# A change to a kernel

A Trainium2 kernel in raw Bass. Each change is traced through the code before it is run; then its result is given, and at the end why.

## The inputs

From the reference program:

~~~python
kernel_name = 'mk_dlrm_tower_d1_rec_r8_031a1e'
~~~

The reference program's inputs, by name, type and shape:

~~~text
dense_ctx: float32 [1024, 16]
ids: int32 [1024, 16]
tbl_0: float32 [1000, 256]
tbl_1: float32 [1250, 256]
tbl_2: float32 [1250, 256]
tbl_3: float32 [1000, 256]
tbl_4: float32 [1000, 256]
tbl_5: float32 [1000, 256]
tbl_6: float32 [1250, 256]
tbl_7: float32 [12500, 256]
tbl_8: float32 [1000, 256]
tbl_9: float32 [1250, 256]
tbl_10: float32 [12500, 256]
tbl_11: float32 [1250, 256]
tbl_12: float32 [12500, 256]
tbl_13: float32 [12500, 256]
tbl_14: float32 [12500, 256]
tbl_15: float32 [12500, 256]
W_top1: float32 [64, 512]
b_top1: float32 [512]
W_top2: float32 [512, 256]
b_top2: float32 [256]
W_top3: float32 [256, 1]
L0_rec_Ws: float32 [3, 16, 256]
L0_rec_bs: float32 [3, 16]
~~~

## The kernel

This version passes the check below.

~~~python
from contextlib import ExitStack
import concourse.bass as bass
from concourse import mybir
ALU = mybir.AluOpType
ACT = mybir.ActivationFunctionType
F32 = mybir.dt.float32
I32 = mybir.dt.int32
AX_X = mybir.AxisListType.X
P = 128
B = 1024
F = 16
E = 256
HALVES = E // P
FE = HALVES * P
TILES = B // P
STEPS = F // 2
LAYERS = 3
CTX = 16
H_IN = LAYERS * F + CTX
H1 = 512
H2 = 256
MAIN = [4 * j for j in range(STEPS)]
RING = sum(MAIN[:STEPS - 1])
SLOT = [sum(MAIN[:j]) if j < STEPS - 1 else MAIN[1] + MAIN[2] for j in range(STEPS)]
GROUP = 4
GROUP_SLOT = [SLOT[j] + GROUP * i for j in range(STEPS) for i in range(MAIN[j] // GROUP)]
ROUNDS = len(GROUP_SLOT) // 4
ROUND_STEP = [min(j for j in range(STEPS) if sum(MAIN[:j + 1]) >= 4 * GROUP * (r + 1)) for r in range(ROUNDS)]
DIAG_ROUND = ROUNDS - 2
ODD_ROUND = ROUNDS + 1
N_ROUND = ROUNDS + 2
BANKS = 5
BANK_OF_PRODUCTS = [(0, 0), (0, 1), (1, 0), (1, 1), (2, 0), (2, 1), (3, 1)]
BANK_ROUND = [1, 3, 6, 7, ODD_ROUND]
BANK_COLS = [GROUP * P] * 4 + [2 * P]
SUM_SLOTS = sum(BANK_COLS) // P
POOL_G_FIRST = [0] * STEPS
POOL_G = [0, 0, 1, 1, 2, 2, 3, 2]
POOL_G_LAST = [0, 1, 2, 3, 3, 4, 4, 4]
GATHERED_AT = [[], [], [0], [1, 2], [3], [4], [], [5, 6, 7]]
N_DVE = STEPS
N_POOL = sum(g > 0 for g in POOL_G)
XBANKS = 4
ACC_OF_BANK = [0, 1, 1, 0, 1]
ACC_OF_PT = 0
SETUP_STEPS = 10
SHARED = 6
def pool_features(t):
    if isinstance(t, int) and t in (0, TILES - 1):
        return POOL_G_LAST if t else POOL_G_FIRST
    return POOL_G
def pool_count(t, j):
    if isinstance(t, int) and t == 0:
        return 0
    return N_POOL * (t - 1) + sum(g > 0 for g in pool_features(t)[:j + 1])
def place(r):
    return r if r < DIAG_ROUND else r + 1
def rounds_of(slots):
    return [i // 4 for i, first in enumerate(GROUP_SLOT) if any(first <= s < first + GROUP for s in slots)]
def last_round(slots, before=ROUNDS):
    return place(max(r for r in rounds_of(slots) if r < before))
def build(nc, dense_ctx, ids, tables, W_top1, b_top1, W_top2, b_top2, W_top3, Ws, bs, out):
    with ExitStack() as ctx:
        def sb(name, shape, dt=F32):
            return ctx.enter_context(nc.sbuf_tensor(name, shape, dt))
        def ps(name, shape, dt=F32):
            return ctx.enter_context(nc.psum_tensor(name, shape, dt))
        def sem(name):
            return ctx.enter_context(nc.semaphore(name))
        idx = sb("idx", [P, 2, F], I32)
        rows = sb("rows", [P, F, E])
        xt = sb("xt", [P, 2, F, FE])
        prod = sb("prod", [P, RING, FE])
        diag = sb("diag", [P, F, FE])
        odd = sb("odd", [P, STEPS, FE])
        relu0 = sb("relu0", [P, SUM_SLOTS, P])
        pt = sb("pt", [P, GROUP * P])
        y = sb("y", [P, 2, F // 4, F // 2, 4 * F])
        h = sb("h", [P, 2, P])
        ident = sb("ident", [P, P])
        fold = sb("fold", [P, 2 * F])
        z0_part = sb("z0_part", [P, P])
        second = sb("second", [P, 1])
        w_rows = sb("w_rows", [LAYERS * F, E])
        w0 = sb("w0", [P, HALVES, 2, 2 * F])
        w0_half = sb("w0_half", [P, HALVES, 2 * F])
        w12 = sb("w12", [P, HALVES, 2 * F])
        bias_all = sb("bias_all", [P, LAYERS * F])
        bias_masked = sb("bias_masked", [P, F])
        bias0 = sb("bias0", [P, 1])
        bias0_2nd = sb("bias0_2nd", [P, 1])
        bias_bank = sb("bias_bank", [P, 3])
        vec_rows = sb("vec_rows", [8, P])
        vec = sb("vec", [P, 8])
        w1 = sb("w1", [H_IN, H1])
        w2 = sb("w2", [P, H1 // P, H2])
        h_t = sb("h_t", [H_IN, P])
        hid1 = sb("hid1", [P, H1 // P, P])
        hid2 = sb("hid2", [P, H2 // P, P])
        score = sb("score", [1, B])
        x_ps = [ps(f"x_ps{i}", [P, 2, FE]) for i in range(XBANKS)]
        acc = [ps(f"acc{i}", [P, GROUP * P]) for i in range(2)]
        p_ps = ps("p_ps", [P, F // 4, 2, F, 4])
        mlp = ps("mlp", [P, H1])
        late_banks = [bank[:, :, :].rearrange("p f e -> p (f e)") for bank in x_ps[1:4]]
        idx_loaded = [sem(f"idx_loaded{i}") for i in range(2)]
        ctx_loaded = [sem(f"ctx_loaded{i}") for i in range(2)]
        weights_loaded = sem("weights_loaded")
        rows_landed = [sem(f"rows_landed{j}") for j in range(STEPS)]
        zeroed = sem("zeroed")
        ident_ready = sem("ident_ready")
        setup_turned = sem("setup_turned")
        setup_copied = sem("setup_copied")
        setup_step = sem("setup_step")
        turned = sem("turned")
        copied = sem("copied")
        squared = sem("squared")
        dve_mult = sem("dve_mult")
        pool_mult = sem("pool_mult")
        odd_mult = sem("odd_mult")
        rounds_done = sem("rounds_done")
        projected = sem("projected")
        relued = sem("relued")
        pt_copied = sem("pt_copied")
        z0_summed = sem("z0_summed")
        z0_copied = sem("z0_copied")
        z0_folded = sem("z0_folded")
        z0_ready = sem("z0_ready")
        p_ready = sem("p_ready")
        y_ready = sem("y_ready")
        y_summed = sem("y_summed")
        y_shared = sem("y_shared")
        h_turned = sem("h_turned")
        h_copied = sem("h_copied")
        hid1_ready = sem("hid1_ready")
        hid1_relued = sem("hid1_relued")
        hid2_ready = sem("hid2_ready")
        hid2_relued = sem("hid2_relued")
        zero_ready = sem("zero_ready")
        score_ready = sem("score_ready")
        score_copied = sem("score_copied")
        out_written = sem("out_written")
        ids_t = ids.rearrange("(t p) f -> t p f", p=P)
        ctx_t = dense_ctx.rearrange("(t p) c -> t p c", p=P)
        def need(eng, semaphore, value):
            if not isinstance(value, int) or value > 0:
                eng.wait_ge(semaphore, value)
        def over_tiles(eng, tile):
            for t in range(3):
                tile(t, t % 2)
            with eng.Fori(0, (TILES - 4) // 2) as pair:
                tile(2 * pair + 3, 1)
                tile(2 * pair + 4, 0)
            tile(TILES - 1, (TILES - 1) % 2)
        def loads(t, parity):
            return 8 * (t - parity) + 16
        def scaled(t, layer, half, i):
            if is_last(t):
                return 4 * t + 3 * (layer - 1) + (3 if half else 2 if i >= F // 4 else 1)
            return 4 * t + 2 * (layer - 1) + half + 1
        def slots_of(j, features, others):
            return [SLOT[j] + 2 * j * f + g for f in features for g in others]
        def free_slots(eng, t, j, slots):
            if j == STEPS - 1:
                eng.wait_ge(rounds_done, N_ROUND * t + last_round(slots, before=ROUNDS - 2) + 1)
            elif not is_first(t):
                eng.wait_ge(rounds_done, N_ROUND * (t - 1) + last_round(slots) + 1)
        def is_first(t):
            return isinstance(t, int) and t == 0
        def is_last(t):
            return isinstance(t, int) and t == TILES - 1
        def exists(t):
            return not isinstance(t, int) or 0 <= t < TILES
        def mlp_bank(t):
            if isinstance(t, int) and t >= TILES - 3:
                return late_banks[t - (TILES - 3)]
            return mlp
        def tower(t, c):
            if is_last(t):
                return (late_banks[2], late_banks[0], acc[0], acc[1])[c][:, 0:P]
            return mlp_bank(t)[:, c * P:(c + 1) * P]
        def chunks(t, n, c):
            return n * t + (c + 1 if is_last(t) else n)
        block = ctx.enter_context(nc.Block())
        @block.sync
        def _(sp):
            sp.dma_start(idx[:, 0, :], ids_t[0]).then_inc(idx_loaded[0], 16)
            sp.dma_start(idx[:, 1, :], ids_t[1]).then_inc(idx_loaded[1], 16)
            sp.dma_start(w_rows[:, :], Ws.rearrange("l o e -> (l o) e")).then_inc(weights_loaded, 16)
            sp.dma_start(vec_rows[0:4, :], b_top1.rearrange("(c p) -> c p", p=P)).then_inc(weights_loaded, 16)
            sp.dma_start(vec_rows[4:6, :], b_top2.rearrange("(c p) -> c p", p=P)).then_inc(weights_loaded, 16)
            sp.dma_start(vec_rows[6:8, :], W_top3.rearrange("(c p) o -> c (p o)", p=P)).then_inc(weights_loaded, 16)
            sp.dma_start(bias_all[:, :], bs.rearrange("l o -> (l o)").partition_broadcast(P)).then_inc(weights_loaded, 16)
            sp.dma_start(w1[:, :], W_top1).then_inc(weights_loaded, 16)
            sp.dma_start(w2[:, :, :], W_top2.rearrange("(c p) n -> p c n", p=P)).then_inc(weights_loaded, 16)
            sp.dma_start(h[:, 0, LAYERS * F:H_IN], ctx_t[0]).then_inc(ctx_loaded[0], 16)
            sp.dma_start(h[:, 1, LAYERS * F:H_IN], ctx_t[1]).then_inc(ctx_loaded[1], 16)
            def load_idx(t, parity):
                sp.wait_ge(turned, STEPS * (t - 1))
                sp.dma_start(idx[:, parity, :], ids_t[t]).then_inc(idx_loaded[parity], 16)
            def load_ctx(t, parity):
                sp.wait_ge(h_turned, t - 1)
                sp.dma_start(h[:, parity, LAYERS * F:H_IN], ctx_t[t]).then_inc(ctx_loaded[parity], 16)
            load_idx(2, 0)
            load_idx(3, 1)
            with sp.Fori(0, TILES // 2 - 2) as pair:
                for parity in range(2):
                    load_idx(2 * pair + 4 + parity, parity)
                    load_ctx(2 * pair + 2 + parity, parity)
            load_ctx(TILES - 2, 0)
            load_ctx(TILES - 1, 1)
            sp.wait_ge(score_copied, TILES)
            sp.dma_start(out.rearrange("b o -> o b"), score[:, :]).then_inc(out_written, 16)
            sp.wait_ge(out_written, 16)
        @block.gpsimd
        def _(pool):
            pool.memset(ident[:, :], 0.0).then_inc(zeroed, 1)
            pool.wait_ge(zeroed, 1)
            pool.affine_select(out=ident[:, :], in_=ident[:, :], compare_op=ALU.not_equal, fill=1.0,
                               base=0, pattern=[[-1, P]], channel_multiplier=1).then_inc(ident_ready, 1)
            def gather(parity, j):
                for f in (2 * j, 2 * j + 1):
                    pool.indirect_dma_start(
                        out=rows[:, f, :], out_offset=None, in_=tables[f],
                        in_offset=bass.IndirectOffsetOnAxis(ap=idx[:, parity, f:f + 1], axis=0),
                    ).then_inc(rows_landed[j], 16)
            def multiply(t, parity, j):
                pool.wait_ge(copied, STEPS * t + j + 1)
                n = pool_features(t)[j]
                free_slots(pool, t, j, slots_of(j, (0, 1), range(n)))
                new_x = xt[:, parity, 2 * j:2 * j + 2, :]
                old_x = xt[:, parity, 0:n, :]
                out_ = prod[:, SLOT[j]:SLOT[j] + MAIN[j], :].rearrange("p (f g) e -> p f g e", f=2)[:, :, 0:n, :]
                if n == 1:
                    pool.tensor_tensor(out_[:, :, 0, :], old_x.to_broadcast([P, 2, FE]), new_x,
                                       ALU.mult).then_inc(pool_mult, 1)
                else:
                    pool.tensor_tensor(out_, old_x.unsqueeze(1).to_broadcast([P, 2, n, FE]),
                                       new_x.unsqueeze(2).to_broadcast([P, 2, n, FE]),
                                       ALU.mult).then_inc(pool_mult, 1)
            def multiply_odd(t, parity):
                pool.wait_ge(copied, STEPS * t + STEPS)
                need(pool, rounds_done, N_ROUND * t)
                by_pair = xt[:, parity, :, :].rearrange("p (j two) e -> p j two e", two=2)
                pool.tensor_tensor(odd[:, :, :], by_pair[:, :, 0, :], by_pair[:, :, 1, :],
                                   ALU.mult).then_inc(odd_mult, 1)
            def tile(t, parity):
                for j in range(STEPS):
                    if j == 2 and exists(t + 1):
                        pool.wait_ge(idx_loaded[1 - parity], loads(t + 1, 1 - parity))
                    if pool_features(t)[j]:
                        multiply(t, parity, j)
                    if j == STEPS - 1 and not is_first(t):
                        multiply_odd(t, parity)
                    if exists(t + 1):
                        for g in GATHERED_AT[j]:
                            if is_first(t):
                                pool.wait_ge(turned, g + 1)
                            gather(1 - parity, g)
                if is_first(t):
                    multiply_odd(t, parity)
            pool.wait_ge(idx_loaded[0], 16)
            for j in range(STEPS):
                gather(0, j)
            over_tiles(pool, tile)
        @block.scalar
        def _(act):
            act.wait_ge(setup_step, 2)
            act.wait_ge(setup_turned, 1)
            for half in range(HALVES):
                turned_w = mlp[:, half * 64:half * 64 + LAYERS * F]
                act.copy(w0[:, half, 0, 0:F], turned_w[:, 0:F])
                act.copy(w0[:, half, 1, F:2 * F], turned_w[:, 0:F])
                act.mul(w0_half[:, half, 0:F], turned_w[:, 0:F], 0.5)
                act.copy(w12[:, half, :], turned_w[:, F:3 * F])
            act.copy(vec[:, :], mlp[:, P:P + 8]).then_inc(setup_copied, 1)
            def features(t, parity, j):
                act.wait_ge(turned, STEPS * t + j + 1)
                if j == 0 and exists(t - 2):
                    act.wait_ge(projected, t - 1)
                    act.wait_ge(odd_mult, t - 1)
                act.copy(xt[:, parity, 2 * j:2 * j + 2, :], x_ps[j % XBANKS][:, :, :]).then_inc(copied, 1)
            def squares(t, parity, q):
                if q == 0:
                    need(act, rounds_done, N_ROUND * (t - 1) + DIAG_ROUND + 1 if exists(t - 1) else 0)
                act.wait_ge(copied, STEPS * t + 2 * q + 2)
                act.activation(diag[:, 4 * q:4 * q + 4, :], xt[:, parity, 4 * q:4 * q + 4, :],
                               ACT.Square).then_inc(squared, 1)
            def relu_bank(t, k):
                act.wait_ge(rounds_done, N_ROUND * t + BANK_ROUND[k] + 1)
                if k == 0 and exists(t - 1):
                    act.wait_ge(z0_summed, t)
                n = BANK_COLS[k] // P
                act.activation(relu0[:, GROUP * k:GROUP * k + n, :].rearrange("p n b -> p (n b)"),
                               acc[ACC_OF_BANK[k]][:, 0:BANK_COLS[k]], ACT.Relu,
                               bias=bias_bank[:, max(k - 2, 0):max(k - 2, 0) + 1], scale=2.0).then_inc(relued, 1)
            def copy_pt(t):
                act.wait_ge(projected, t + 1)
                need(act, p_ready, t)
                act.copy(pt[:, :], acc[ACC_OF_PT][:, :]).then_inc(pt_copied, 1)
            def copy_z0_part(t):
                act.wait_ge(z0_summed, t + 1)
                act.copy(z0_part[:, :], mlp[:, 0:P]).then_inc(z0_copied, 1)
            def copy_z0(t, parity):
                act.wait_ge(z0_folded, t + 1)
                act.wait_ge(ctx_loaded[parity], loads(t, parity))
                act.copy(h[:, parity, 0:F], mlp[:, 0:F]).then_inc(z0_ready, 1)
            def sum_layer(t, parity, layer, half, outputs=F // 2):
                for i in range(outputs):
                    if i == 0 or is_last(t) and half == 0 and i == F // 4:
                        act.wait_ge(y_ready, scaled(t, layer, half, i))
                    o = layer * F + half * (F // 2) + i
                    last = act.activation(y[:, half, :, i, :], y[:, half, :, i, :], ACT.Relu,
                                          bias=bias_all[:, o:o + 1], accum_out=h[:, parity, o:o + 1])
                last.then_inc(y_summed, 1)
            def copy_h(t):
                act.wait_ge(h_turned, t + 1)
                act.copy(h_t[:, :], tower(t, 0)[0:H_IN, :]).then_inc(h_copied, 1)
            def relu_hid1(t):
                for c in range(H1 // P):
                    act.wait_ge(hid1_ready, chunks(t, H1 // P, c))
                    act.activation(hid1[:, c, :], tower(t, c), ACT.Relu,
                                   bias=vec[:, c:c + 1]).then_inc(hid1_relued, 1)
            def relu_hid2(t):
                for c in range(H2 // P):
                    act.wait_ge(hid2_ready, chunks(t, H2 // P, c))
                    act.activation(hid2[:, c, :], tower(t, c), ACT.Relu,
                                   bias=vec[:, 4 + c:5 + c]).then_inc(hid2_relued, 1)
            def copy_score(t):
                act.wait_ge(score_ready, t + 1)
                act.copy(score[:, bass.ts(t, P)], tower(t, 2)[0:1, :]).then_inc(score_copied, 1)
            def tile(t, parity):
                one, two, three = exists(t - 1), exists(t - 2), exists(t - 3)
                other = 1 - parity
                features(t, parity, 3)
                features(t, parity, 4)
                if three:
                    copy_h(t - 3)
                if one:
                    relu_bank(t - 1, 2)
                if two:
                    sum_layer(t - 2, parity, 1, 1)
                features(t, parity, 5)
                if three:
                    relu_hid1(t - 3)
                if one:
                    relu_bank(t - 1, 3)
                features(t, parity, 6)
                if one:
                    relu_bank(t - 1, 4)
                features(t, parity, 7)
                if three:
                    relu_hid2(t - 3)
                squares(t, parity, 0)
                if three:
                    copy_score(t - 3)
                if two:
                    sum_layer(t - 2, parity, 2, 0)
                if exists(t + 1):
                    features(t + 1, other, 0)
                squares(t, parity, 1)
                if one:
                    copy_z0_part(t - 1)
                relu_bank(t, 0)
                if two:
                    sum_layer(t - 2, parity, 2, 1)
                if one:
                    copy_z0(t - 1, other)
                if exists(t + 1):
                    features(t + 1, other, 1)
                copy_pt(t)
                squares(t, parity, 2)
                if exists(t + 1):
                    features(t + 1, other, 2)
                relu_bank(t, 1)
                squares(t, parity, 3)
                if one:
                    sum_layer(t - 1, other, 1, 0)
            def finish(t, parity):
                other = 1 - parity
                relu_bank(t, 2)
                sum_layer(t - 1, other, 1, 1, F // 2 - SHARED)
                copy_h(t - 2)
                relu_bank(t, 3)
                relu_bank(t, 4)
                relu_hid1(t - 2)
                sum_layer(t - 1, other, 2, 0)
                sum_layer(t - 1, other, 2, 1, F // 2 - SHARED)
                relu_hid2(t - 2)
                copy_h(t - 1)
                sum_layer(t, parity, 1, 0)
                sum_layer(t, parity, 1, 1, F // 2 - SHARED)
                copy_score(t - 2)
                relu_hid1(t - 1)
                sum_layer(t, parity, 2, 0)
                relu_hid2(t - 1)
                sum_layer(t, parity, 2, 1, F // 2 - SHARED)
                copy_score(t - 1)
                copy_h(t)
                relu_hid1(t)
                relu_hid2(t)
                copy_score(t)
            for j in range(3):
                features(0, 0, j)
            act.wait_ge(setup_step, SETUP_STEPS)
            over_tiles(act, tile)
            finish(TILES - 1, (TILES - 1) % 2)
        @block.vector
        def _(dve):
            dve.memset(w0[:, :, :, :], 0.0).then_inc(setup_step, 1)
            dve.memset(w0_half[:, :, :], 0.0).then_inc(setup_step, 1)
            dve.memset(h[:, :, H_IN:P], 0.0)
            dve.memset(fold[:, F:2 * F], 0.0)
            steps = [2]
            def link(instruction):
                instruction.then_inc(setup_step, 1)
                steps[0] += 1
                dve.wait_ge(setup_step, steps[0])
            dve.wait_ge(ident_ready, 1)
            dve.wait_ge(weights_loaded, 16 * 7)
            link(dve.tensor_reduce(fold[:, 0:F], ident[:, :].rearrange("p (k o) -> p o k", o=F), AX_X, ALU.add))
            link(dve.tensor_reduce(second[:, :], ident[:, :].rearrange("p (k o) -> p k o", o=2 * F)[:, :, F:2 * F],
                                   mybir.AxisListType.XY, ALU.add))
            link(dve.tensor_tensor(bias_masked[:, :], fold[:, 0:F], bias_all[:, 0:F], ALU.mult))
            link(dve.tensor_reduce(bias0[:, :], bias_masked[:, :], AX_X, ALU.add))
            link(dve.tensor_tensor(bias0_2nd[:, :], bias0[:, :], second[:, :], ALU.mult))
            link(dve.tensor_scalar(bias_bank[:, 0:1], bias0[:, :], 2.0, None, ALU.mult))
            link(dve.tensor_tensor(bias_bank[:, 1:2], bias0[:, :], bias0_2nd[:, :], ALU.add))
            link(dve.scalar_tensor_tensor(out=bias_bank[:, 2:3], in0=bias0_2nd[:, :], scalar=-2.0,
                                          in1=bias_bank[:, 0:1], op0=ALU.mult, op1=ALU.add))
            assert steps[0] == SETUP_STEPS
            def multiply(t, parity, j, feature=None):
                dve.wait_ge(copied, STEPS * t + j + 1)
                g0, g1 = pool_features(t)[j], 2 * j
                free_slots(dve, t, j, slots_of(j, (0, 1) if feature is None else (feature,), range(g0, g1)))
                n = g1 - g0
                out_ = prod[:, SLOT[j]:SLOT[j] + MAIN[j], :].rearrange("p (f g) e -> p f g e", f=2)[:, :, g0:g1, :]
                if feature is None:
                    a = xt[:, parity, g0:g1, :].unsqueeze(1).to_broadcast([P, 2, n, FE])
                    b = x_ps[j % XBANKS][:, :, :].unsqueeze(2).to_broadcast([P, 2, n, FE])
                    dve.tensor_tensor(out_, a, b, ALU.mult).then_inc(dve_mult, 1)
                else:
                    b = x_ps[j % XBANKS][:, feature:feature + 1, :].to_broadcast([P, n, FE])
                    dve.tensor_tensor(out_[:, feature, :, :], xt[:, parity, g0:g1, :], b, ALU.mult).then_inc(dve_mult, 1)
            def copy_z0_part(t):
                dve.wait_ge(z0_summed, t + 1)
                dve.tensor_copy(z0_part[:, :], mlp[:, 0:P]).then_inc(z0_copied, 1)
            def copy_z0(t, parity):
                dve.wait_ge(z0_folded, t + 1)
                dve.wait_ge(ctx_loaded[parity], loads(t, parity))
                dve.tensor_copy(h[:, parity, 0:F], mlp[:, 0:F]).then_inc(z0_ready, 1)
            def scale_layer(t, parity, layer, half):
                if layer == 1 and half == 0:
                    dve.wait_ge(z0_ready, t + 1)
                    dve.wait_ge(p_ready, t + 1)
                if layer == 1:
                    need(dve, y_summed, 4 * t - 1 + half if exists(t - 1) else 0)
                    if half == 1 and is_last(t):
                        dve.wait_ge(y_shared, 2)
                if layer == 2 and half == 0:
                    dve.wait_ge(y_summed, 4 * t + 2)
                    if isinstance(t, int) and t >= TILES - 2:
                        dve.wait_ge(y_shared, 2 * (t - (TILES - 2)) + 1)
                n = F // 4 if is_last(t) and half == 0 else F // 2
                for i in range(0, F // 2, n):
                    o = half * (F // 2) + i
                    a = p_ps[:, :, layer - 1, o:o + n, :].rearrange("p c o i -> p c (o i)")
                    b = h[:, parity, (layer - 1) * F:layer * F]
                    dve.tensor_tensor(y[:, half, :, i:i + n, :].rearrange("p c o (i g) -> p c (o i) g", g=F),
                                      a.unsqueeze(3).to_broadcast([P, F // 4, n * 4, F]),
                                      b.unsqueeze(1).unsqueeze(1).to_broadcast([P, F // 4, n * 4, F]),
                                      ALU.mult).then_inc(y_ready, 1)
            def share_layer(t, parity, layer):
                dve.wait_ge(zero_ready, 1)
                dve.wait_ge(y_ready, scaled(t, layer, 1, F // 2))
                for i in range(F // 2 - SHARED, F // 2):
                    o = layer * F + F // 2 + i
                    last = dve.scalar_tensor_tensor(out=y[:, 1, :, i, :], in0=y[:, 1, :, i, :],
                                                    scalar=bias_all[:, o:o + 1],
                                                    in1=zero.unsqueeze(1).to_broadcast([P, F // 4, 4 * F]),
                                                    op0=ALU.add, op1=ALU.max, accum_out=h[:, parity, o:o + 1])
                last.then_inc(y_shared, 1)
            def tile(t, parity):
                one, two = exists(t - 1), exists(t - 2)
                other = 1 - parity
                if two:
                    scale_layer(t - 2, parity, 1, 1)
                multiply(t, parity, 1)
                multiply(t, parity, 2)
                multiply(t, parity, 3)
                if two:
                    scale_layer(t - 2, parity, 2, 0)
                multiply(t, parity, 4)
                if two:
                    scale_layer(t - 2, parity, 2, 1)
                multiply(t, parity, 5)
                multiply(t, parity, 6)
                if is_last(t):
                    multiply(t, parity, 7, 0)
                if one:
                    scale_layer(t - 1, other, 1, 0)
                if not is_last(t):
                    multiply(t, parity, 7, 0)
                multiply(t, parity, 7, 1)
            def finish(t, parity):
                other = 1 - parity
                dve.memset(zero, 0.0).then_inc(zero_ready, 1)
                scale_layer(t - 1, other, 1, 1)
                share_layer(t - 1, other, 1)
                scale_layer(t - 1, other, 2, 0)
                copy_z0_part(t)
                scale_layer(t - 1, other, 2, 1)
                copy_z0(t, parity)
                share_layer(t - 1, other, 2)
                scale_layer(t, parity, 1, 0)
                scale_layer(t, parity, 1, 1)
                share_layer(t, parity, 1)
                scale_layer(t, parity, 2, 0)
                scale_layer(t, parity, 2, 1)
                share_layer(t, parity, 2)
            zero = x_ps[0][:, 0, 0:1]
            over_tiles(dve, tile)
            finish(TILES - 1, (TILES - 1) % 2)
        @block.tensor
        def _(pe):
            pe.wait_ge(weights_loaded, 16 * 7)
            pe.wait_ge(ident_ready, 1)
            for half in range(HALVES):
                pe.transpose(mlp[:, half * 64:half * 64 + LAYERS * F], w_rows[:, half * P:(half + 1) * P],
                             ident[0:LAYERS * F, 0:LAYERS * F])
            pe.transpose(mlp[:, P:P + 8], vec_rows[:, :], ident[0:8, 0:8]).then_inc(setup_turned, 1)
            def turn(t, j):
                pe.wait_ge(rows_landed[j], 32 * t + 32)
                if j >= XBANKS or exists(t - 1):
                    before = t if j >= XBANKS else t - 1
                    jb = (j - XBANKS) % STEPS
                    pe.wait_ge(copied, STEPS * before + jb + 1)
                    if jb > 0:
                        pe.wait_ge(dve_mult, N_DVE * before + (jb if jb < STEPS - 1 else N_DVE))
                for f in range(2):
                    for half in range(HALVES):
                        last = pe.transpose(x_ps[j % XBANKS][:, f, half * P:(half + 1) * P],
                                            rows[:, 2 * j + f, half * P:(half + 1) * P], ident[:, :])
                last.then_inc(turned, 1)
            def bank_free(t, k):
                if k == 0:
                    need(pe, relued, BANKS * (t - 1) + 4 if exists(t - 1) else 0)
                elif k == 1:
                    need(pe, relued, BANKS * t)
                elif k == 2:
                    pe.wait_ge(relued, BANKS * t + 2)
                elif k == 3:
                    pe.wait_ge(pt_copied, t + 1)
                elif k == 4:
                    pe.wait_ge(relued, BANKS * t + 3)
            def contract(t, k, second_half, groups, weights, cols):
                for half in range(HALVES):
                    for c in range(4):
                        last = pe.matmul(acc[ACC_OF_BANK[k]][32 * c:32 * c + 32, 0:cols], weights[:, half, :],
                                         groups[c][:, :, half * P:(half + 1) * P],
                                         start=(not second_half and half == 0),
                                         stop=((second_half or k == BANKS - 1) and half == HALVES - 1),
                                         tile_position=(0, 32 * c))
                last.then_inc(rounds_done, 1)
            def product_round(t, r):
                j = ROUND_STEP[r]
                bank, second_half = BANK_OF_PRODUCTS[r]
                pe.wait_ge(dve_mult, N_DVE * t + (N_DVE if r == ROUNDS - 1 else j))
                need(pe, pool_mult, pool_count(t, j))
                if not second_half:
                    bank_free(t, bank)
                groups = [prod[:, GROUP_SLOT[4 * r + c]:GROUP_SLOT[4 * r + c] + GROUP, :] for c in range(4)]
                contract(t, bank, second_half, groups, w0[:, :, second_half, :], GROUP * P)
            def diag_round(t):
                pe.wait_ge(squared, 4 * t + 4)
                bank_free(t, 3)
                contract(t, 3, 0, [diag[:, 4 * c:4 * c + 4, :] for c in range(4)], w0_half, GROUP * P)
            def odd_round(t):
                pe.wait_ge(odd_mult, t + 1)
                bank_free(t, 4)
                contract(t, 4, 0, [odd[:, 2 * c:2 * c + 2, :] for c in range(4)], w0[:, :, 0, :], 2 * P)
            def project(t, parity):
                pe.wait_ge(copied, STEPS * t + STEPS)
                pe.wait_ge(relued, BANKS * t + 1)
                for half in range(HALVES):
                    for c in range(4):
                        last = pe.matmul(acc[ACC_OF_PT][32 * c:32 * c + 32, :], w12[:, half, :],
                                         xt[:, parity, 4 * c:4 * c + 4, half * P:(half + 1) * P],
                                         start=(half == 0), stop=(half == HALVES - 1), tile_position=(0, 32 * c))
                last.then_inc(projected, 1)
            def turn_pt(t):
                pe.wait_ge(pt_copied, t + 1)
                need(pe, y_ready, 4 * t)
                for i in range(4):
                    last = pe.transpose(p_ps[:, :, :, :, i].rearrange("p c l o -> p (c l o)"),
                                        pt[:, i * P:(i + 1) * P], ident[:, :])
                last.then_inc(p_ready, 1)
            def sum_z0(t):
                pe.wait_ge(relued, BANKS * (t + 1))
                if exists(t - 2):
                    pe.wait_ge(score_copied, t - 2 if is_last(t) else t - 1)
                for n in range(SUM_SLOTS):
                    c = n % 4
                    last = pe.matmul(mlp[32 * c:32 * c + 32, 0:P], fold[:, :], relu0[:, n, :],
                                     start=(n < 4), stop=(n >= SUM_SLOTS - 4), tile_position=(0, 32 * c))
                last.then_inc(z0_summed, 1)
            def fold_z0(t):
                pe.wait_ge(z0_copied, t + 1)
                pe.matmul(mlp[:, 0:F], z0_part[:, :], fold[:, 0:F], start=True, stop=True).then_inc(z0_folded, 1)
            def turn_h(t, parity, newest):
                pe.wait_ge(ctx_loaded[parity], loads(t, parity))
                pe.wait_ge(y_summed, 4 * t + 4)
                if isinstance(t, int) and t >= TILES - 2:
                    pe.wait_ge(y_shared, 2 * (t - (TILES - 2)) + 2)
                if mlp_bank(t) is mlp:
                    pe.wait_ge(z0_ready, newest + 1)
                pe.transpose(tower(t, 0), h[:, parity, :], ident[:, :]).then_inc(h_turned, 1)
            def top1(t):
                pe.wait_ge(h_copied, t + 1)
                for c in range(H1 // P):
                    pe.matmul(tower(t, c), w1[:, c * P:(c + 1) * P], h_t[:, :],
                              start=True, stop=True).then_inc(hid1_ready, 1)
            def top2(t):
                for m in range(H2 // P):
                    for c in range(H1 // P):
                        if m == 0:
                            pe.wait_ge(hid1_relued, chunks(t, H1 // P, c))
                        last = pe.matmul(tower(t, m), w2[:, c, m * P:(m + 1) * P], hid1[:, c, :],
                                         start=(c == 0), stop=(c == H1 // P - 1))
                    last.then_inc(hid2_ready, 1)
            def top3(t):
                for c in range(H2 // P):
                    pe.wait_ge(hid2_relued, chunks(t, H2 // P, c))
                    last = pe.matmul(tower(t, 2)[0:1, :], vec[:, 6 + c:7 + c], hid2[:, c, :],
                                     start=(c == 0), stop=(c == H2 // P - 1))
                last.then_inc(score_ready, 1)
            def tile(t, parity):
                one, two, three = exists(t - 1), exists(t - 2), exists(t - 3)
                turn(t, 3)
                turn(t, 4)
                if one:
                    product_round(t - 1, 6)
                turn(t, 5)
                if three:
                    top1(t - 3)
                turn(t, 6)
                if one:
                    odd_round(t - 1)
                if three:
                    top2(t - 3)
                turn(t, 7)
                product_round(t, 0)
                if three:
                    top3(t - 3)
                if exists(t + 1):
                    turn(t + 1, 0)
                if one:
                    sum_z0(t - 1)
                product_round(t, 1)
                if one:
                    turn_pt(t - 1)
                product_round(t, 2)
                if one:
                    fold_z0(t - 1)
                if exists(t + 1):
                    turn(t + 1, 1)
                project(t, parity)
                if exists(t + 1):
                    turn(t + 1, 2)
                product_round(t, 3)
                product_round(t, 4)
                if two and not is_last(t):
                    turn_h(t - 2, parity, t - 1)
                diag_round(t)
                if not is_last(t):
                    product_round(t, 5)
            def finish(t, parity):
                product_round(t, 5)
                product_round(t, 6)
                turn_h(t - 2, parity, t - 1)
                odd_round(t)
                top1(t - 2)
                sum_z0(t)
                top2(t - 2)
                fold_z0(t)
                turn_pt(t)
                top3(t - 2)
                turn_h(t - 1, 1 - parity, t)
                top1(t - 1)
                top2(t - 1)
                top3(t - 1)
                turn_h(t, parity, t)
                top1(t)
                top2(t)
                top3(t)
            for j in range(3):
                turn(0, j)
            pe.wait_ge(setup_copied, 1)
            pe.wait_ge(setup_step, SETUP_STEPS)
            over_tiles(pe, tile)
            finish(TILES - 1, (TILES - 1) % 2)
_TABLES = [f"tbl_{f}" for f in range(F)]
_INS = ["dense_ctx", "ids", *_TABLES, "W_top1", "b_top1", "W_top2", "b_top2", "W_top3", "L0_rec_Ws", "L0_rec_bs"]
def kernel(**inputs):
    import numpy as np
    import concourse.bacc as bacc
    from concourse.bass_utils import run_bass_kernel_spmd
    nc = bacc.Bacc("TRN2", target_bir_lowering=False, num_devices=1)
    arrays, args = {}, {}
    for name in _INS:
        a = np.ascontiguousarray(inputs[name])
        arrays[f"in_{name}"] = a
        args[name] = nc.dram_tensor(f"in_{name}", a.shape, mybir.dt.from_np(a.dtype), kind="ExternalInput").ap()
    out = nc.dram_tensor("out", (B, 1), F32, kind="ExternalOutput").ap()
    build(nc, args["dense_ctx"], args["ids"], [args[n] for n in _TABLES], args["W_top1"], args["b_top1"],
          args["W_top2"], args["b_top2"], args["W_top3"], args["L0_rec_Ws"], args["L0_rec_bs"], out)
    r = run_bass_kernel_spmd(nc, [arrays], core_ids=[0])
    return r.results[0]["out"]
~~~

## The check

Each version is built for the chip and then run in the instruction-level simulator with its race detector on. The run must end, and the outputs must be finite and agree with the reference within bounds. A version can fail by a data race, a semaphore race, a deadlock, NaN or inf, wrong values, a read of memory that it has not written, or a refusal by the build. The simulator fills memory that was never written with NaN and refuses most reads of bytes that still belong to an earlier tile.

## Change 1, to the kernel above

~~~diff
--- before.py
+++ after.py
@@ -45,6 +45,7 @@
 ACC_OF_PT = 0
 SETUP_STEPS = 10
 SHARED = 6
+ACT_G = 4
 def pool_features(t):
     if isinstance(t, int) and t in (0, TILES - 1):
         return POOL_G_LAST if t else POOL_G_FIRST
@@ -76,6 +77,7 @@
         relu0 = sb("relu0", [P, SUM_SLOTS, P])
         pt = sb("pt", [P, GROUP * P])
         y = sb("y", [P, 2, F // 4, F // 2, 4 * F])
+        p_sb = sb("p_sb", [P, F // 4, 2, F, 4])
         h = sb("h", [P, 2, P])
         ident = sb("ident", [P, P])
         fold = sb("fold", [P, 2 * F])
@@ -127,6 +129,8 @@
         z0_folded = sem("z0_folded")
         z0_ready = sem("z0_ready")
         p_ready = sem("p_ready")
+        p_copied = sem("p_copied")
+        y_begun = sem("y_begun")
         y_ready = sem("y_ready")
         y_summed = sem("y_summed")
         y_shared = sem("y_shared")
@@ -265,15 +269,16 @@
             over_tiles(pool, tile)
         @block.scalar
         def _(act):
-            act.wait_ge(setup_step, 2)
-            act.wait_ge(setup_turned, 1)
-            for half in range(HALVES):
-                turned_w = mlp[:, half * 64:half * 64 + LAYERS * F]
-                act.copy(w0[:, half, 0, 0:F], turned_w[:, 0:F])
-                act.copy(w0[:, half, 1, F:2 * F], turned_w[:, 0:F])
-                act.mul(w0_half[:, half, 0:F], turned_w[:, 0:F], 0.5)
-                act.copy(w12[:, half, :], turned_w[:, F:3 * F])
-            act.copy(vec[:, :], mlp[:, P:P + 8]).then_inc(setup_copied, 1)
+            def copy_weights():
+                act.wait_ge(setup_step, 2)
+                act.wait_ge(setup_turned, 1)
+                for half in range(HALVES):
+                    turned_w = mlp[:, half * 64:half * 64 + LAYERS * F]
+                    act.copy(w0[:, half, 0, 0:F], turned_w[:, 0:F])
+                    act.copy(w0[:, half, 1, F:2 * F], turned_w[:, 0:F])
+                    act.mul(w0_half[:, half, 0:F], turned_w[:, 0:F], 0.5)
+                    act.copy(w12[:, half, :], turned_w[:, F:3 * F])
+                act.copy(vec[:, :], mlp[:, P:P + 8]).then_inc(setup_copied, 1)
             def features(t, parity, j):
                 act.wait_ge(turned, STEPS * t + j + 1)
                 if j == 0 and exists(t - 2):
@@ -305,7 +310,25 @@
                 act.wait_ge(z0_folded, t + 1)
                 act.wait_ge(ctx_loaded[parity], loads(t, parity))
                 act.copy(h[:, parity, 0:F], mlp[:, 0:F]).then_inc(z0_ready, 1)
+            def copy_p(t):
+                act.wait_ge(p_ready, t + 1)
+                act.copy(p_sb[:, :, :, :, :], p_ps[:, :, :, :, :]).then_inc(p_copied, 1)
+            def begin_layer(t, parity, layer):
+                if layer == 1:
+                    act.wait_ge(z0_ready, t + 1)
+                    act.wait_ge(p_copied, t + 1)
+                else:
+                    act.wait_ge(y_summed, 4 * t + 2)
+                    if isinstance(t, int) and t >= TILES - 2:
+                        act.wait_ge(y_shared, 2 * (t - (TILES - 2)) + 1)
+                a = p_sb[:, :, layer - 1, :, :].rearrange("p c (h o) i -> p h c (o i)", h=2)
+                by_g = y[:, :, :, :, :].rearrange("p h c o (i g) -> p h c (o i) g", g=F)
+                for g in range(ACT_G):
+                    z_g = h[:, parity, (layer - 1) * F + g:(layer - 1) * F + g + 1]
+                    last = act.mul(by_g[:, :, :, :, g], a, z_g)
+                last.then_inc(y_begun, 1)
             def sum_layer(t, parity, layer, half, outputs=F // 2):
+                act.wait_ge(y_begun, 2 * t + layer)
                 for i in range(outputs):
                     if i == 0 or is_last(t) and half == 0 and i == F // 4:
                         act.wait_ge(y_ready, scaled(t, layer, half, i))
@@ -340,6 +363,7 @@
                     relu_bank(t - 1, 2)
                 if two:
                     sum_layer(t - 2, parity, 1, 1)
+                    begin_layer(t - 2, parity, 2)
                 features(t, parity, 5)
                 if three:
                     relu_hid1(t - 3)
@@ -366,9 +390,12 @@
                     sum_layer(t - 2, parity, 2, 1)
                 if one:
                     copy_z0(t - 1, other)
+                    copy_p(t - 1)
                 if exists(t + 1):
                     features(t + 1, other, 1)
                 copy_pt(t)
+                if one:
+                    begin_layer(t - 1, other, 1)
                 squares(t, parity, 2)
                 if exists(t + 1):
                     features(t + 1, other, 2)
@@ -383,13 +410,17 @@
                 copy_h(t - 2)
                 relu_bank(t, 3)
                 relu_bank(t, 4)
+                begin_layer(t - 1, other, 2)
                 relu_hid1(t - 2)
                 sum_layer(t - 1, other, 2, 0)
                 sum_layer(t - 1, other, 2, 1, F // 2 - SHARED)
                 relu_hid2(t - 2)
                 copy_h(t - 1)
+                copy_p(t)
+                begin_layer(t, parity, 1)
                 sum_layer(t, parity, 1, 0)
                 sum_layer(t, parity, 1, 1, F // 2 - SHARED)
+                begin_layer(t, parity, 2)
                 copy_score(t - 2)
                 relu_hid1(t - 1)
                 sum_layer(t, parity, 2, 0)
@@ -402,6 +433,7 @@
                 copy_score(t)
             for j in range(3):
                 features(0, 0, j)
+            copy_weights()
             act.wait_ge(setup_step, SETUP_STEPS)
             over_tiles(act, tile)
             finish(TILES - 1, (TILES - 1) % 2)
@@ -452,7 +484,7 @@
             def scale_layer(t, parity, layer, half):
                 if layer == 1 and half == 0:
                     dve.wait_ge(z0_ready, t + 1)
-                    dve.wait_ge(p_ready, t + 1)
+                    dve.wait_ge(p_copied, t + 1)
                 if layer == 1:
                     need(dve, y_summed, 4 * t - 1 + half if exists(t - 1) else 0)
                     if half == 1 and is_last(t):
@@ -465,13 +497,14 @@
                 for i in range(0, F // 2, n):
                     o = half * (F // 2) + i
                     a = p_ps[:, :, layer - 1, o:o + n, :].rearrange("p c o i -> p c (o i)")
-                    b = h[:, parity, (layer - 1) * F:layer * F]
-                    dve.tensor_tensor(y[:, half, :, i:i + n, :].rearrange("p c o (i g) -> p c (o i) g", g=F),
-                                      a.unsqueeze(3).to_broadcast([P, F // 4, n * 4, F]),
-                                      b.unsqueeze(1).unsqueeze(1).to_broadcast([P, F // 4, n * 4, F]),
+                    b = h[:, parity, (layer - 1) * F + ACT_G:layer * F]
+                    out_ = y[:, half, :, i:i + n, :].rearrange("p c o (i g) -> p c (o i) g", g=F)[:, :, :, ACT_G:F]
+                    dve.tensor_tensor(out_, a.unsqueeze(3).to_broadcast([P, F // 4, n * 4, F - ACT_G]),
+                                      b.unsqueeze(1).unsqueeze(1).to_broadcast([P, F // 4, n * 4, F - ACT_G]),
                                       ALU.mult).then_inc(y_ready, 1)
             def share_layer(t, parity, layer):
                 dve.wait_ge(zero_ready, 1)
+                dve.wait_ge(y_begun, 2 * t + layer)
                 dve.wait_ge(y_ready, scaled(t, layer, 1, F // 2))
                 for i in range(F // 2 - SHARED, F // 2):
                     o = layer * F + F // 2 + i
@@ -523,12 +556,12 @@
             finish(TILES - 1, (TILES - 1) % 2)
         @block.tensor
         def _(pe):
-            pe.wait_ge(weights_loaded, 16 * 7)
-            pe.wait_ge(ident_ready, 1)
-            for half in range(HALVES):
-                pe.transpose(mlp[:, half * 64:half * 64 + LAYERS * F], w_rows[:, half * P:(half + 1) * P],
-                             ident[0:LAYERS * F, 0:LAYERS * F])
-            pe.transpose(mlp[:, P:P + 8], vec_rows[:, :], ident[0:8, 0:8]).then_inc(setup_turned, 1)
+            def turn_weights():
+                pe.wait_ge(weights_loaded, 16 * 7)
+                for half in range(HALVES):
+                    pe.transpose(mlp[:, half * 64:half * 64 + LAYERS * F], w_rows[:, half * P:(half + 1) * P],
+                                 ident[0:LAYERS * F, 0:LAYERS * F])
+                pe.transpose(mlp[:, P:P + 8], vec_rows[:, :], ident[0:8, 0:8]).then_inc(setup_turned, 1)
             def turn(t, j):
                 pe.wait_ge(rows_landed[j], 32 * t + 32)
                 if j >= XBANKS or exists(t - 1):
@@ -565,6 +598,9 @@
             def product_round(t, r):
                 j = ROUND_STEP[r]
                 bank, second_half = BANK_OF_PRODUCTS[r]
+                if is_first(t) and r == 0:
+                    pe.wait_ge(setup_copied, 1)
+                    pe.wait_ge(setup_step, SETUP_STEPS)
                 pe.wait_ge(dve_mult, N_DVE * t + (N_DVE if r == ROUNDS - 1 else j))
                 need(pe, pool_mult, pool_count(t, j))
                 if not second_half:
@@ -693,10 +729,10 @@
                 top1(t)
                 top2(t)
                 top3(t)
+            pe.wait_ge(ident_ready, 1)
             for j in range(3):
                 turn(0, j)
-            pe.wait_ge(setup_copied, 1)
-            pe.wait_ge(setup_step, SETUP_STEPS)
+            turn_weights()
             over_tiles(pe, tile)
             finish(TILES - 1, (TILES - 1) % 2)
 _TABLES = [f"tbl_{f}" for f in range(F)]
~~~

### Trace

1. The diff, hunk by hunk.
- `ACT_G = 4`: new constant.
- `p_sb` [P, 4, 2, 16, 4] fp32, new SBUF tensor.
- Semaphores `p_copied` and `y_begun` are added.
- ACT: the weight copies become `copy_weights()`.
- ACT: `copy_p` (p_ps to p_sb), `begin_layer` (strips g = 0..3 of both y halves), and a `y_begun` wait in `sum_layer`.
- ACT `tile` and `finish`: call sites for these, and `copy_weights()` after three `features`.
- DVE `scale_layer`: waits `p_copied` instead of `p_ready` and writes only g = 4..15. `share_layer` also waits `y_begun`.
- PE: the mlp weight transposes move after `turn(0, 0..2)`. The `setup_copied`/`setup_step` waits move into `product_round(0, 0)`.

2. Space, in bytes per partition. Large ones: rows 16384, xt 32768, prod 84*1024 = 86016, diag 16384, odd 8192, relu0 9216, pt 2048, y 16384; sum 187392. The rest: idx 128, h 1024, ident 512, fold 128, z0_part 512, second 4, w_rows 1024, w0 512, w0_half 256, w12 256, bias_all 192, bias_masked 64, three small biases 20, vec_rows 512, vec 32, w1 2048, w2 4096, h_t 512, hid1 2048, hid2 1024, score 4096; sum 19000. Before: 206392. With p_sb's 2048: 208440. The Trainium skill's SBUF page gives about 208 KiB usable. About 4400 remain, enough for small per-tensor padding. PSUM stays at 4+2+1+1 = 8 banks.

3. Shapes. `by_g` is [P, 2, 4, 32, 16] with strides h 2048, c 512, (o i) 16, because o steps 64 and i steps 16 with count 4. Indexing g leaves [P, 2, 4, 32]. `a` from p_sb has h step 32, c step 128, (o i) step 1: also [P, 2, 4, 32]. Three free dims each. `z_g` is a [P, 1] SBUF scale, which the ScalarE page allows. `copy_p` has four free dims at most, contiguous on both sides, and the ISA layout has four step/count pairs. The DVE out is [P, 4, 4n, 12], a broadcast over 12, b over the slice `(layer - 1) * F + ACT_G:layer * F`: three free dims. Value at (o, i, g) is p[o, i]*h[g] from both engines, so the arithmetic is unchanged.

4. Setup order. Could PE use weights early? The first use of `w0` is `product_round(0, 0)`, which now waits `setup_copied` 1 and `setup_step` 10. `project(0)` and `diag_round(0)` follow on PE's queue. ACT reaches `copy_weights` after `features(0, 0, 0..2)`, needing `turned` 3, which PE issues before `turn_weights()`. The latter waits `weights_loaded` 112, and `ident_ready` is waited earlier. No cycle: PE's `turn(0, 3..7)` need `copied`/`dve_mult` only, and DVE setup needs only loads and ident. ACT then sits at `setup_step` 10, supplied by DVE alone. The next mlp writer is `sum_z0(0)` in tile 1, after the `setup_copied` wait, so the ACT reads of mlp are finished. w1, w2 and vec_rows are covered by the same 112.

5. p_ps bank. Can ACT's `copy_p(t)` read collide with a DVE read or a PE write? The PSUM page makes even read against read an error. `turn_pt(t)` waits `y_ready` 4t, so all DVE reads for t-1 are complete before `p_ready` t+1. DVE's next read follows `dve.wait_ge(p_copied, t + 1)`. The next PE write waits `y_ready` 4(t+1), whose increments follow that wait. For t = 7 only 4t = 28 is needed. All three accesses are chained.

6. p_sb reuse. `begin_layer(t-2, 2)` runs early in tile t, `copy_p(t-1)` later in the same tile, `begin_layer(t-1, 1)` after `p_copied` t. In finish, `begin_layer(6, 2)` precedes `copy_p(7)`. On ACT, `sum_layer(t-2, 2, 0)`, in finish `sum_layer(6, 2, 0)`, waits the `y_begun` of that `begin_layer` before `copy_p`, so the older reads are complete before the overwrite, and the new reads have a semaphore wait.

7. Same-engine reads in `begin_layer`. Layer 1 reads z0 columns after `z0_ready` t+1. Layer 2 reads columns 16..19, written by accumulator outputs, after `y_summed` 4t+2. `sum_layer` and `share_layer` wait `y_begun` 2t+layer: tile 0 gives 1, 2; tile 3 gives 7, 8; tile 7 gives 15, 16. Only ACT increments it, in that order. Every ACT-written strip has a completed producer.

8. Overwriting y, steady state. In tile t, `sum_layer(t-2, 2, 1)` comes before `copy_z0(t-1)` on ACT. `begin_layer(t-1, 1)` waits that copy's `z0_ready`, so the old sums are done. DVE strips g = 4..15 and ACT strips g = 0..3 never share a byte. DVE still waits `y_summed` 4t-1, 4t and 4t+2.

9. Finish, where DVE also reads and writes y half 1. Does `begin_layer(7, 1)` overwrite half 1 while `share_layer(6, 2)` runs? It waits only `z0_ready` 8 and `p_copied` 8. DVE's `copy_z0(7)` precedes `share_layer(6, other, 2)`, and `turn_pt(7)` waits only `pt_copied` 8 and `y_ready` 28, so neither wait orders it. The call sits behind `copy_h(6)` on ACT, though. That waits `h_turned` 7, and PE's `turn_h(6)` executes `pe.wait_ge(y_shared, 2 * (t - (TILES - 2)) + 2)` = 2, the increment of `share_layer(6, 2)`. The suspicion is closed by that chain.
For layer 2, `begin_layer(6, 2)` waits `y_shared` 1 and `begin_layer(7, 2)` waits 3, the layer-1 shares.

10. Deadlock in the steady tile. ACT `copy_p(t-1)` needs `turn_pt(t-1)`, which PE issues before `fold_z0(t-1)`. ACT has already waited on the latter in `copy_z0`. `turn_pt` needs `y_ready` 4(t-1) from DVE's `scale_layer(t-2, 2, 1)`, before `multiply(t, 5)`. Of ACT's sums that needs `y_summed` 4(t-2)+2, early in ACT's tile; before it on DVE's queue `multiply(t, 4)` also waits `copied` and `rounds_done`. `begin_layer(t-2, 2)` adds waits already met by ACT's own sums. DVE's `scale_layer(t-1, 1, 0)` waits `p_copied` t, which ACT reaches without DVE's step 7: the rounds before it need `dve_mult` through steps 4 and 5, and `project(t)` only needs `copied` and `relued`.

11. Deadlock in finish. DVE: scale(6,1,1), share(6,1) on `y_begun` 13 from tile 7, scale(6,2,0), copy_z0_part(7), scale(6,2,1), copy_z0(7), share(6,2) on 14. ACT issues `begin_layer(6, 2)` after `relu_bank(7, 4)` with `y_shared` 1 and `y_summed` 26 met. PE does fold_z0(7), turn_pt(7), top3(5), turn_h(6), the last needing `y_summed` 28 and `y_shared` 2. ACT then does copy_h(6), copy_p(7), begin(7,1), freeing DVE's scale(7,1,0). share(7,1) needs `y_ready` 31 and `y_begun` 15, giving `y_shared` 3 for `begin_layer(7, 2)`; share(7,2) gets 16. Each wait has an earlier supplier.

12. Weighing. No fault stands. The riskiest new access is `begin_layer(7, 1)` writing half 1 of y against DVE's `share_layer(6, 2)`, closed by the `y_shared` wait of `turn_h(6)` reached through `copy_h`. Residual doubt lies in the four-free-dim `copy_p` and the space margin. The forecast is a pass.

Verdict before the run: it passes the check (chance of passing: 88 in 100).

### Result

The version passed the check.

## Why change 1 passed

A near version failed with a data race:

~~~text
PsumBankConflict: PSUM bank conflict (core 0): Activation READ(p_ps) and the earlier DVE READ(p_ps) both use PSUM bank 6, partitions 0-31, and nothing orders them: the earlier instruction is DVE instruction #30 and engine Activation is only synchronized with DVE instructions through #25.
Prior Instruction I-1543 : DVE TensorTensor out=[dt.float32@y_set+2052:[[4096, 128], [16, 128], [1, 12]]] in=[dt.float32@p_ps_set+32:[[512, 128], [128, 4], [1, 32], [0, 12]], dt.float32@h_set+4:[[256, 128], [0, 4], [0, 32], [1, 12]]] op=AluOpType.mult  update:S[y_ready]++1
[cut]
~~~

From that version to this one (the hunks that bear on the fault; one other is left out):

~~~diff
--- before.py
+++ after.py
@@ -78,4 +78,5 @@
         pt = sb("pt", [P, GROUP * P])
         y = sb("y", [P, 2, F // 4, F // 2, 4 * F])
+        p_sb = sb("p_sb", [P, F // 4, 2, F, 4])
         h = sb("h", [P, 2, P])
         ident = sb("ident", [P, P])
@@ -129,4 +130,5 @@
         z0_ready = sem("z0_ready")
         p_ready = sem("p_ready")
+        p_copied = sem("p_copied")
         y_begun = sem("y_begun")
         y_ready = sem("y_ready")
@@ -309,18 +311,20 @@
                 act.wait_ge(ctx_loaded[parity], loads(t, parity))
                 act.copy(h[:, parity, 0:F], mlp[:, 0:F]).then_inc(z0_ready, 1)
+            def copy_p(t):
+                act.wait_ge(p_ready, t + 1)
+                act.copy(p_sb[:, :, :, :, :], p_ps[:, :, :, :, :]).then_inc(p_copied, 1)
             def begin_layer(t, parity, layer):
                 if layer == 1:
                     act.wait_ge(z0_ready, t + 1)
-                    act.wait_ge(p_ready, t + 1)
+                    act.wait_ge(p_copied, t + 1)
                 else:
                     act.wait_ge(y_summed, 4 * t + 2)
                     if isinstance(t, int) and t >= TILES - 2:
                         act.wait_ge(y_shared, 2 * (t - (TILES - 2)) + 1)
+                a = p_sb[:, :, layer - 1, :, :].rearrange("p c (h o) i -> p h c (o i)", h=2)
+                by_g = y[:, :, :, :, :].rearrange("p h c o (i g) -> p h c (o i) g", g=F)
                 for g in range(ACT_G):
                     z_g = h[:, parity, (layer - 1) * F + g:(layer - 1) * F + g + 1]
-                    for half in range(2):
-                        a = p_ps[:, :, layer - 1, half * (F // 2):(half + 1) * (F // 2), :].rearrange("p c o i -> p c (o i)")
-                        out_ = y[:, half, :, :, :].rearrange("p c o (i g) -> p c (o i) g", g=F)[:, :, :, g]
-                        last = act.mul(out_, a, z_g)
+                    last = act.mul(by_g[:, :, :, :, g], a, z_g)
                 last.then_inc(y_begun, 1)
             def sum_layer(t, parity, layer, half, outputs=F // 2):
@@ -387,4 +391,5 @@
                 if one:
                     copy_z0(t - 1, other)
+                    copy_p(t - 1)
                 if exists(t + 1):
                     features(t + 1, other, 1)
@@ -412,4 +417,5 @@
                 relu_hid2(t - 2)
                 copy_h(t - 1)
+                copy_p(t)
                 begin_layer(t, parity, 1)
                 sum_layer(t, parity, 1, 0)
@@ -479,5 +485,5 @@
                 if layer == 1 and half == 0:
                     dve.wait_ge(z0_ready, t + 1)
-                    dve.wait_ge(p_ready, t + 1)
+                    dve.wait_ge(p_copied, t + 1)
                 if layer == 1:
                     need(dve, y_summed, 4 * t - 1 + half if exists(t - 1) else 0)
~~~

The likeliest break was bank 6, which holds `p_ps`: ACT and DVE both need the projected values there. The PSUM page states the deciding rule. Two different engines may not access one bank and quadrant together, and reads against reads are included.

Here ACT reads `p_ps` only in `copy_p`. DVE starts its layer-1 scaling after `dve.wait_ge(p_copied, t + 1)`. Before the copy, `act.wait_ge(p_ready, t + 1)` follows PE's `need(pe, y_ready, 4 * t)`, so the previous tile's DVE reads are done. `begin_layer` then reads `p_sb` in SBUF.

In the near version, `begin_layer` read `p_ps` itself and before their layer-1 reads both engines waited for `z0_ready` and `p_ready`, which do not order one engine's reads against the other's. The message names DVE #30, with `p_ps_set+32` and `y_set+2052`, which is layer 1, half 1. Counting 12 setup instructions, 8 in tile 0 and 9 in tile 1 makes #30 `scale_layer(0, 0, 1, 1)`. The ACT reader is likely `begin_layer(0, 0, 1)`, since ACT was synchronized only through DVE #25. The message does not print the ACT instruction. `p_copied` and the SBUF copy remove that overlap.

The trace in hindsight. The forecast was right. Step 5 decided it: `copy_p` lies between `p_ready` and `p_copied`, with `y_ready` 4t before the write of `turn_pt(t)` and 4(t+1) before the next one.

Step 4 is false where it says `turn(0, 3..7)` "need `copied`/`dve_mult` only": every `turn` also waits `rows_landed[j]` for 32t + 32, here 32, and `turn(0, 3)` waits for nothing else. Its no-cycle conclusion stands, because the tile-0 gathers need only the ids.

The sums of step 2 recount to 208440 bytes with about 4400 left; its padding allowance was a guess. The pass settles for the build and the simulator both doubts of step 12, the space margin and the operand of `copy_p`. Neither is run on a chip.

To carry over. When a second engine takes over part of work whose input lies in PSUM, check read against read on that bank and quadrant. A copy to SBUF helps if the other engine's PSUM reads wait for the copy and the copy waits for their earlier reads.
